# A change to a kernel

A Trainium2 kernel in raw Bass. Each change is traced through the code before it is run; then its result is given, and at the end why.

## The inputs

From the reference program:

~~~python
kernel_name = 'mk_perceiver_d1_seqx_r4_0f7a23'
~~~

The reference program's inputs, by name, type and shape:

~~~text
x: float32 [8, 64, 256]
ctx_1024: float32 [8, 1601, 256]
mask_BxSxS2_bf0: bool [8, 64, 1601]
L0_xattn_Wq: float32 [256, 256]
L0_xattn_bq: float32 [256]
L0_xattn_Wk: float32 [256, 256]
L0_xattn_bk: float32 [256]
L0_xattn_Wv: float32 [256, 256]
L0_xattn_bv: float32 [256]
L0_xattn_Wo: float32 [256, 256]
L0_xattn_bo: float32 [256]
L0_attn_Wq: float32 [16, 16, 256]
L0_attn_bq: float32 [16, 16]
L0_attn_Wk: float32 [16, 16, 256]
L0_attn_bk: float32 [16, 16]
L0_attn_Wv: float32 [16, 16, 256]
L0_attn_bv: float32 [16, 16]
L0_attn_Wo: float32 [256, 256]
L0_attn_bo: float32 [256]
L0_ffn_W_r: float32 [256, 256]
L0_ffn_W_k: float32 [256, 256]
L0_ffn_W_v: float32 [256, 256]
L0_ffn_mu_r: float32 [256]
L0_ffn_mu_k: float32 [256]
~~~

## The kernel

This version passes the check below. Parts that the changes do not touch are left out, as marked.

~~~python
import concourse.bass as bass
from concourse import mybir
from contextlib import ExitStack
F32 = mybir.dt.float32
F32R = mybir.dt.float32r
BF16 = mybir.dt.bfloat16
I32 = mybir.dt.int32
U8 = mybir.dt.uint8
ALU = mybir.AluOpType
ACT = mybir.ActivationFunctionType
AX = mybir.AxisListType
P = 128
C_ID, C_PAIR, C_HEAD, C_SIDE = 0, 128, 160, 168
CONSTS = 176
class Ring:
    def __init__(self, banks, filled, freed, per_batch=0):
        self.banks, self.filled, self.freed = banks, filled, freed
        self.n, self.turns = len(banks), per_batch // len(banks)
    def bank(self, u):
        return self.banks[u % self.n]
    def count(self, u, batch):
        return batch * self.turns + u // self.n if self.turns else u // self.n
    def wait_free(self, eng, u, batch=0):
        if u >= self.n:
            eng.wait_ge(self.freed[u % self.n], self.count(u, batch))
    def wait_filled(self, eng, u, batch=0):
        eng.wait_ge(self.filled[u % self.n], self.count(u, batch) + 1)
    def last_fills(self, us):
        last = {}
        for u in us:
            last[u % self.n] = u
        return [(n, u // self.n + 1) for n, u in last.items()]
    def wait_taken(self, eng, us, batch=0):
        for n, count in self.last_fills(us):
            eng.wait_ge(self.freed[n], batch * self.turns + count if self.turns else count)
def perceiver_layer(
    nc, x, ctx, mask, Wq, bq, Wk, bk, Wv, bv, Wo, bo,
    sWq, sbq, sWk, sbk, sWv, sbv, sWo, sbo, fWr, fWk, fWv, mu_r, mu_k, consts, out,
):
    B, LQ, D = x.shape
    LK = ctx.shape[1]
    H = 16
    DK = D // H
    DH = D // P
    G = H // 2
    PAIR = 2 * DK
    KT = -(-LK // P)
    KTAIL = LK - (KT - 1) * P
    KPAD = KT * P
    CH = 402
    NCH = 4
    KS = NCH * CH
    T = B * LQ
    TJ = T // P
    LAST = B - 1
    QSCALE = -1.0 / DK ** 0.5
    MASKED = 2.0 ** 60
    PADDED = 2.0 ** 100
    EPS = 1e-5
    RSQRT_SEED = 0x5F3759DF
    assert T % P == 0 and KS >= LK and CH % 2 == 0 and 2 * LQ == P
    PT_TILES = [range(0, 2), range(2, 6), range(6, 10), range(10, 13)]
    LAST_PT = len(PT_TILES) - 1
    NV = NC = (KT + 1) // 2
    NK = DH * NCH
    NW = 7
    def turns_of(*turns):
        return [[(item.rstrip("0123456789"), int(item.lstrip("PVCKWYXQ"))) for item in turn.split()] for turn in turns]
    WORK = turns_of(
# ... lines 70 to 78 left out
    WORK_LAST = turns_of(
# ... lines 80 to 88 left out
    EARLY = TJ - 1
    def uses(work):
        order = [("P", g, n) if kind == "P" else (kind, n) for g in range(G) for kind, n in work[g]]
        return {item: n for n, item in enumerate(order)}
    USE, USE_LAST = uses(WORK), uses(WORK_LAST)
    PER = len(USE)
    PIECES = [range(0, 4), range(4, 8), range(8, 12), range(12, KT)]
    XQ = {item: n for n, item in enumerate([("X", 0), ("X", 1), ("Q", 0), ("Q", 1)])}
    FIRST = [("C", n) for n in range(NC)] + [("K", n) for n in range(NK)]
    FUSE = {item: n for n, item in enumerate(FIRST)}
    BASE = len(FIRST)
    STAGES = ["Y", "X", "QK", "V", "S0", "S1", "T0", "T1", "O", "OT", "Y2", "X3", "F", "FV"]
    SKEW = [0, 1, 2, 3]
    TAIL = sorted(((n, j) for n in range(len(STAGES)) for j in range(TJ) if j >= EARLY or n >= 3),
                  key=lambda nj: (nj[0] + SKEW[nj[1]], nj[1]))
    TAIL = [(STAGES[n], j) for n, j in TAIL]
    TUSE = {item: n for n, item in enumerate(TAIL)}
    with ExitStack() as stack:
        def sb(name, shape, dt):
            return stack.enter_context(nc.sbuf_tensor(name, shape, dt))
        def sem(name):
            return stack.enter_context(nc.semaphore(name))
        context = sb("context", [P, KT, D], F32)
        ctxT_hi = sb("ctxT_hi", [P, DH, KPAD], F32R)
        ctxT_lo = sb("ctxT_lo", [P, DH, KPAD], F32R)
        keysT = sb("keysT", [P, 2, DH, KS], F32)
        k_stack = sb("k_stack", [3 * PAIR, G, KS], F32R)
        q_stack = sb("q_stack", [3 * PAIR, G, P], F32R)
        probs = sb("probs", [P, 2, KPAD], F32)
        probsT = sb("probsT", [P, 4, KT, P], F32)
        values = sb("values", [P, KT, D], F32)
        mask_b = sb("mask_b", [P, LK], U8)
        mask_add = sb("mask_add", [P, KS], BF16)
        wk_hi = sb("wk_hi", [P, DH, D], F32R)
# ... lines 123 to 136 left out
        precip = sb("precip", [P, 4], F32)
        pair_recip = sb("pair_recip", [P, 4, PAIR], F32)
        recipT = sb("recipT", [P, P], F32)
        prod = sb("prod", [P, 2, LQ], F32)
# ... lines 141 to 148 left out
        ident = cst[:, C_ID:C_ID + P]
        pair_mask = cst[:, C_PAIR:C_PAIR + PAIR]
        head_mask = cst[:, C_HEAD:C_HEAD + H // DH]
        side_mask = cst[:, C_SIDE:C_SIDE + 2]
        flat_pT = probsT[:, :, :, :].rearrange("p a b c -> p (a b c)")
        flat_p = probs[:, :, :].rearrange("p a b -> p (a b)")
        flat_v = values[:, :, :].rearrange("p a b -> p (a b)")
        flat_c = context[:, :, :].rearrange("p a b -> p (a b)")
        flat_k = keysT[:, :, :, :].rearrange("p a b c -> p (a b c)")
        def part(flat, at, *shape):
            size = 1
            for s in shape:
                size *= s
            v = flat[:, at:at + size]
            if len(shape) == 2:
                return v.rearrange("p (a b) -> p a b", b=shape[1])
            if len(shape) == 3:
                return v.rearrange("p (a b c) -> p a b c", b=shape[1], c=shape[2])
            return v.rearrange("p (a b c d) -> p a b c d", b=shape[1], c=shape[2], d=shape[3])
        xn = part(flat_p, 0, TJ, D)
        xnT = part(flat_p, TJ * D, DH, T)
        w_raw = part(flat_v, 0, 3, DH, D)
        q_pair = part(flat_pT, 2560, DH, B, 2, LQ)
        q_pair_hi = part(flat_c, 0, DH, B, 2, LQ)
        q_pair_lo = part(flat_pT, 4608, DH, B, 2, LQ)
        Q_LO_TILE = 4608 // (KT * P)
        score_banks = stack.enter_context(nc.psum_tensor("score_banks", [P, NCH, 512], F32))
        ring_banks = [stack.enter_context(nc.psum_tensor(f"ring{n}", [P, 512], F32)) for n in range(3)]
        pv_bank = stack.enter_context(nc.psum_tensor("pv_bank", [P, 512], F32))
        q_dram = nc.dram_tensor("q_pairs", (2, B, DH, P, P), F32, kind="Internal").ap()
        x_loaded = sem("x_loaded")
        w_loaded = [sem(f"w_loaded{n}") for n in range(3)]
        piece_loaded = [sem(f"piece_loaded{n}") for n in range(len(PIECES))]
        bias_loaded = sem("bias_loaded")
        small_loaded = sem("small_loaded")
        context_loaded = sem("context_loaded")
        mask_loaded = sem("mask_loaded")
        q_stored = sem("q_stored")
        q_first_loaded = sem("q_first_loaded")
        q_second_loaded = sem("q_second_loaded")
        stacked = [sem(f"stacked{g}") for g in range(G)]
        tail_w_loaded = sem("tail_w_loaded")
        out_stored = sem("out_stored")
        dve_step = sem("dve_step")
        act_step = sem("act_step")
        pads_ready = sem("pads_ready")
        xn_ready = sem("xn_ready")
        q_scale_ready = sem("q_scale_ready")
        q_pair_ready = sem("q_pair_ready")
        q_hi_ready = sem("q_hi_ready")
        q_lo_ready = sem("q_lo_ready")
        bo_added = sem("bo_added")
        w_hi_ready = sem("w_hi_ready")
# ... lines 202 to 213 left out
        ring = Ring(ring_banks, [sem(f"filled{n}") for n in range(3)], [sem(f"freed{n}") for n in range(3)], PER)
        xq = Ring([score_banks[:, n, :] for n in range(NCH)], [sem(f"xq_filled{n}") for n in range(4)], [sem(f"xq_freed{n}") for n in range(4)])
        tail_banks = [score_banks[:, n, :] for n in range(NCH)] + [r[:, :] for r in ring_banks] + [pv_bank[:, :]]
        tring = Ring(tail_banks, [sem(f"tfilled{n}") for n in range(8)], [sem(f"tfreed{n}") for n in range(8)])
        assert PER % 3 == 0
        def use(item, last=False):
            return BASE + (USE_LAST if last else USE)[item]
        w_nat = part(flat_k, 0, NW, DH, D)
        wT6 = part(flat_c, 0, 6, DH, D)
        wT1 = sb("wT1", [P, DH, D], F32)
        def wT(n):
            return wT6[:, n] if n < 6 else wT1
        W_Q, W_K, W_V, W_O, W_FR, W_FK, W_FV = range(NW)
        HH = H // DH
        VW = DK + 1
# ... lines 229 to 246 left out
        xn3_ready = sem("xn3_ready")
        scaled_ready = sem("scaled_ready")
        relu_ready = sem("relu_ready")
        ka_ready = sem("ka_ready")
        sum_ready = sem("sum_ready")
        def wait_qk(eng, j):
            if j < EARLY:
                ring.wait_taken(eng, [use(("QK", j), True)], LAST)
            else:
                tring.wait_taken(eng, [TUSE["QK", j]])
        max2 = sb("max2", [P, TJ, DH, HH], F32)
        recip2 = sb("recip2", [P, TJ, H], F32)
        SMALL = 16 * 10
        PADS = 3
        block = stack.enter_context(nc.Block())
        @block.sync
        def _(sp):
            sp.dma_start(xres[:, :, :], x.rearrange("(j b) q d -> (b q) j d", b=2)).then_inc(x_loaded, 16)
            sp.dma_start(cst[:, :], consts).then_inc(x_loaded, 16)
            def load_context(b):
                src = ctx[b] if type(b) is int else \
                    ctx.rearrange("b s d -> (b s d)")[bass.ds(b, LK * D)].rearrange("(s d) -> s d", d=D)
                sp.dma_start(context[:, 0:KT - 1, :],
                             src[0:(KT - 1) * P, :].rearrange("(t p) d -> p t d", p=P)).then_inc(context_loaded, 16)
                sp.dma_start(context[0:KTAIL, KT - 1, :], src[(KT - 1) * P:LK, :]).then_inc(context_loaded, 16)
            def load_mask(b):
                for h2 in range(2):
                    src = mask[b] if type(b) is int else \
                        mask.rearrange("b q s -> (b q s)")[bass.ds(b, LQ * LK)].rearrange("(q s) -> q s", s=LK)
                    sp.dma_start(mask_b[h2 * LQ:(h2 + 1) * LQ, :], src).then_inc(mask_loaded, 16)
            def load_q(b, second):
                for n, which in enumerate((0, 1, 0)):
                    src = q_dram[which, b, second] if type(b) is int else \
                        q_dram.rearrange("w b h r c -> (w b h r c)")[bass.ds(b + (which * B * DH + second) * P * P, P * P)]\
                        .rearrange("(r c) -> r c", c=P)
                    sp.dma_start(q_stack[n * PAIR:(n + 1) * PAIR, second * 4:second * 4 + 4, :].bitcast(F32),
                                 src.rearrange("(p r) c -> r p c", p=4))\
                      .then_inc(q_second_loaded if second else q_first_loaded, 16)
            def stack_keys(half):
                for p in range(4):
                    g = 4 * half + p
                    for n, which in enumerate((0, 0, 1)):
                        sp.dma_start(k_stack[n * PAIR:(n + 1) * PAIR, g, :].bitcast(F32),
                                     keysT[p * PAIR:(p + 1) * PAIR, which, half, :])\
                          .then_inc(stacked[g], 16)
            def load_piece(n):
                tiles = PIECES[n]
                full = min(tiles[-1] + 1, KT - 1)
                if full > tiles[0]:
                    sp.dma_start(context[:, tiles[0]:full, :],
                                 ctx[0, tiles[0] * P:full * P, :].rearrange("(t p) d -> p t d", p=P)).then_inc(piece_loaded[n], 16)
                if full <= tiles[-1]:
                    sp.dma_start(context[0:KTAIL, KT - 1, :], ctx[0, (KT - 1) * P:LK, :]).then_inc(piece_loaded[n], 16)
            def load_w(n, w):
                sp.dma_start(w_raw[:, n], w.rearrange("(t p) n -> p t n", p=P)).then_inc(w_loaded[n], 16)
            def store_q(lo, hi):
                for which, src in enumerate((q_pair_hi, q_pair_lo)):
                    for half in range(DH):
                        sp.dma_start(q_dram[which, lo:hi, half].rearrange("b r c -> r b c"),
                                     src[:, half, lo:hi].rearrange("p b a q -> p b (a q)")).then_inc(q_stored, 16)
            for n in range(2):
                load_piece(n)
            load_w(1, Wk)
            load_w(0, Wq)
            for n in range(2, len(PIECES)):
                load_piece(n)
            load_w(2, Wv)
            load_mask(0)
            sp.wait_ge(q_hi_ready, 1)
            sp.wait_ge(q_lo_ready, 1)
            store_q(0, 1)
            sp.wait_ge(q_stored, 64)
            load_q(0, 0)
            ring.wait_taken(sp, [FUSE["K", n] for n in range(NCH)])
            stack_keys(0)
            load_q(0, 1)
            sp.wait_ge(q_hi_ready, 2)
            sp.wait_ge(q_lo_ready, 3)
            store_q(1, B)
            sp.wait_ge(q_stored, 128)
            load_context(1)
            ring.wait_taken(sp, [FUSE["K", NCH + n] for n in range(NCH)])
            stack_keys(1)
            def body(b, more):
                def known(v):
                    return v if type(v) is int else sp.snap(v)
                in_loop = type(b) is not int
                mask_at = known((b + 1) * (LQ * LK) if in_loop else b + 1)
                q_at = known((b + 1) * (DH * P * P) if in_loop else b + 1)
                context_at = known((b + 2) * (LK * D) if in_loop else b + 2)
                made = known(b + 1)
                half_scored, scored = known(b * G + G // 2), known(b * G + G)
                turns = known(b * ring.turns)
                transposed = known(turns + (use(("C", NC - 1)) // 3 + 1))
                projected = [[(n, known(turns + c)) for n, c in ring.last_fills([use(("K", half * NCH + n)) for n in range(NCH)])]
                             for half in range(DH)]
                sp.wait_ge(mask_ready, made)
                sp.nop(nofuse=True)
                load_mask(mask_at)
                sp.wait_ge(scores_ready, half_scored)
                sp.nop(nofuse=True)
                load_q(q_at, 0)
                if more:
                    sp.wait_ge(ring.filled[use(("C", NC - 1)) % 3], transposed)
                    sp.nop(nofuse=True)
                    load_context(context_at)
                for n, count in projected[0]:
                    sp.wait_ge(ring.freed[n], count)
                    sp.nop(nofuse=True)
                stack_keys(0)
                sp.wait_ge(scores_ready, scored)
                sp.nop(nofuse=True)
                load_q(q_at, 1)
                for n, count in projected[1]:
                    sp.wait_ge(ring.freed[n], count)
                    sp.nop(nofuse=True)
                stack_keys(1)
            with sp.Fori(0, LAST - 1) as b:
                body(b, True)
            body(LAST - 1, False)
            for g in range(G):
                sp.wait_ge(stacked[g], 48 * B)
            for n, w in enumerate((sWq, sWk, sWv, sWo, fWr, fWk, fWv)):
                w = w.rearrange("h d e -> (h d) e") if len(w.shape) == 3 else w
                sp.dma_start(w_nat[:, n], w.rearrange("(t p) n -> p t n", p=P)).then_inc(tail_w_loaded, 16)
            out_t = out.rearrange("(j b) q d -> (b q) j d", b=2)
            for j in range(TJ):
                sp.wait_ge(sum_ready, j + 1)
                sp.dma_start(out_t[:, j, :], xres[:, j, :]).then_inc(out_stored, 16)
            sp.wait_ge(out_stored, 16 * TJ)
        @block.gpsimd
        def _(pool):
            for n, v in enumerate((bq, bk)):
                pool.dma_start(cols[:, n, :], v.rearrange("(t p) -> p t", p=P),
                               allow_slow_non_contiguous=True).then_inc(bias_loaded, 16)
            pool.memset(ctxT_hi[:, :, LK:KPAD].bitcast(F32), 0.0).then_inc(pads_ready, 1)
            pool.memset(ctxT_lo[:, :, LK:KPAD].bitcast(F32), 0.0).then_inc(pads_ready, 1)
            pool.memset(mask_add[:, LK:KS], PADDED).then_inc(pads_ready, 1)
            for n in range(2):
                pool.dma_start(bv_row[:, n, :], bv.rearrange("(a n) -> a n", a=1).broadcast_to([P, D]))\
                    .then_inc(small_loaded, 16)
            pool.dma_start(bo_row[:, :], bo.rearrange("(a n) -> a n", a=1).broadcast_to([P, D])).then_inc(small_loaded, 16)
            pool.dma_start(wo[:, :, :], Wo.rearrange("(t p) n -> p t n", p=P)).then_inc(small_loaded, 16)
            for n, v in enumerate((sbq, sbk, sbv)):
                pool.dma_start(sbv_col[:, n, :], v.rearrange("h d -> (h d)").rearrange("(t p) -> p t", p=P),
                               allow_slow_non_contiguous=True)\
                    .then_inc(small_loaded, 16)
            pool.dma_start(sbo_row[:, :], sbo.rearrange("(a n) -> a n", a=1).broadcast_to([P, D]))\
                .then_inc(small_loaded, 16)
            for n, v in enumerate((mu_r, mu_k)):
                pool.dma_start(mus[:, n, 0, :], v.rearrange("(t p) -> p t", p=P),
                               allow_slow_non_contiguous=True).then_inc(small_loaded, 16)
            pool.wait_ge(w_hi_ready, 2)
            nc.gpsimd.tensor_tensor(wv_lo[:, :, :], w_raw[:, 2], wv_hi[:, :, :], ALU.subtract).then_inc(wv_ready, 1)
            pool.wait_ge(small_loaded, SMALL)
            pool.wait_ge(xn_ready, TJ)
            for j in range(TJ):
                nc.gpsimd.tensor_tensor(xres[:, j, :], xres[:, j, :], bo_row[:, :], ALU.add).then_inc(bo_added, 1)
            def add_bias(j):
                pool.wait_ge(xn2_ready, j + 1)
                nc.gpsimd.tensor_tensor(xres[:, j, :], xres[:, j, :], sbo_row[:, :], ALU.add).then_inc(bias_added, 1)
            for j in range(EARLY):
                add_bias(j)
            pool.wait_ge(pv_free, 2 * B + 1)
            for j in range(TJ):
                wait_qk(pool, j)
                if j >= 2:
                    tring.wait_filled(pool, TUSE["S1", j - 2])
                for b2 in range(2):
                    nc.gpsimd.tensor_tensor(
                        k2_diag[:, (j % 2) * 4 + 2 + b2],
                        k2T[:, j, 1, b2 * LQ:(b2 + 1) * LQ].unsqueeze(1).broadcast_to([P, HH, LQ]),
                        head_mask.unsqueeze(2).broadcast_to([P, HH, LQ]), ALU.mult).then_inc(diag_ready[1], 1)
                if j == 1:
                    add_bias(TJ - 1)
        @block.scalar
        def _(act):
            def copy(dst, src):
                return nc.scalar.activation(dst, src, ACT.Copy)
            def context_hi(n, u, b):
                tiles = min(2, KT - 2 * n)
                width = P * tiles if n < NC - 1 else KTAIL
                ring.wait_filled(act, u, b)
                src = ring.bank(u)[:, :].rearrange("p (t k) -> p t k", t=DH)[:, :, 0:width]
                copy(ctxT_hi[:, :, 2 * n * P:2 * n * P + width], src).then_inc(hi_ready, 1)
            def keys_hi(n, u, b, first=False):
                half, c = divmod(n, NCH)
                ring.wait_filled(act, u, b)
                if c == 0 and not first:
                    for g in range(4 * half, 4 * half + 4):
                        act.wait_ge(stacked[g], (b + 1) * 48)
                nc.scalar.activation(keysT[:, 0, half, c * CH:(c + 1) * CH].bitcast(F32R), ring.bank(u)[:, 0:CH],
                                     ACT.Identity, bias=cols[:, 1, half:half + 1]).then_inc(hi_ready, 1)
            def exps(b, g):
                s = b * G + g
                act.wait_ge(masked_ready, s + 1)
                nc.scalar.activation(probs[:, g % 2, 0:KS], probs[:, g % 2, 0:KS], ACT.Exp,
                                     bias=xmin[:, g % 2:g % 2 + 1], scale=-1.0,
                                     accum_out=psums[:, g:g + 1]).then_inc(probs_ready, 1)
            def take_qk(j, bank, freed):
                for n, dst in enumerate((q2T, k2T)):
                    for half in range(DH):
                        at = (n * DH + half) * P
                        last = nc.scalar.activation(dst[:, j, half], bank[:, at:at + P], ACT.Identity,
                                                    bias=sbv_col[:, n, half:half + 1])
                last.then_inc(freed, 1)
            for n in range(NC):
                context_hi(n, FUSE["C", n], 0)
                if n == 2:
                    for half in range(DH):
                        xq.wait_filled(act, XQ["X", half])
                        copy(xnT[:, half, :], xq.bank(XQ["X", half])).then_inc(xq.freed[XQ["X", half]], 1)
                if n == 3:
                    for i, hi in ((1, wk_hi), (2, wv_hi)):
                        act.wait_ge(w_loaded[i], 16)
                        copy(hi[:, :, :], w_raw[:, i]).then_inc(w_hi_ready, 1)
                if n == NC - 1:
                    act.wait_ge(q_scale_ready, 1)
                    for half in range(DH):
                        xq.wait_filled(act, XQ["Q", half])
                        for h2 in range(2):
                            last = nc.scalar.activation(
                                q_pair[:, half, :, h2, :], xq.bank(XQ["Q", half]).rearrange("p (b q) -> p b q", q=LQ),
                                ACT.Identity, bias=q_bias[:, half, h2:h2 + 1], scale=q_scale[:, h2:h2 + 1])
                        last.then_inc(xq.freed[XQ["Q", half]], 1)
            xq.wait_taken(act, [XQ["Q", half] for half in range(DH)])
            for lo, hi in ((0, 1), (1, B)):
                copy(q_pair_hi[:, :, lo:hi].rearrange("p t b a q -> p t (b a q)").bitcast(F32R),
                     q_pair[:, :, lo:hi].rearrange("p t b a q -> p t (b a q)")).then_inc(q_hi_ready, 1)
                for n in range(6) if lo == 0 else range(6, NK):
                    keys_hi(n, FUSE["K", n], 0, first=True)
            exps(0, 0)
            def body(b, last):
                for g in range(G):
                    if g == Q_LO_TILE:
                        act.wait_ge(q_stored, 128)
                    for kind, n in (WORK_LAST if last else WORK)[g]:
                        u = use(("P", g, n) if kind == "P" else (kind, n), last)
                        if kind == "P":
                            ring.wait_filled(act, u, b)
                            bank, tiles = ring.bank(u), PT_TILES[n]
                            done = copy(probsT[:, g % 4, tiles[0]:tiles[-1] + 1, :],
                                        bank[:, 0:len(tiles) * P].rearrange("p (t c) -> p t c", c=P))
                            if g % 4 == 3 and n == LAST_PT:
                                done = copy(recipT[:, :], bank[:, 3 * P:4 * P])
                            done.then_inc(ring.freed[u % 3], 1)
                        if kind == "P" and n == LAST_PT and g < G - 1:
                            exps(b, g + 1)
                        elif kind == "P" and n == LAST_PT and not last:
                            exps(b + 1, 0)
                        if kind == "C":
                            context_hi(n, u, b)
                        if kind == "W":
                            ring.wait_filled(act, u, b)
                            copy(wT(n)[:, :, :], ring.bank(u)[:, :].rearrange("p (t d) -> p t d", t=DH))\
                                .then_inc(ring.freed[u % 3], 1)
                        if kind == "K":
                            keys_hi(n, u, b)
                        if kind == "X":
                            ring.wait_filled(act, u, b)
                            nc.scalar.activation(xnT2[:, n].rearrange("p t c -> p (t c)"), ring.bank(u)[:, 0:D], ACT.Copy)\
                                .then_inc(ring.freed[u % 3], 1)
                        if kind == "QK":
                            ring.wait_filled(act, u, b)
                            take_qk(n, ring.bank(u), ring.freed[u % 3])
            with act.Fori(0, LAST) as b:
                body(b, False)
            body(LAST, True)
            act.wait_ge(pv_free, 2 * B + 1)
            for stage, j in TAIL:
                u = TUSE[stage, j]
                if stage in ("Y", "O", "Y2", "FV"):
                    continue
                tring.wait_filled(act, u)
                bank, freed = tring.bank(u), tring.freed[u % tring.n]
                if stage == "X":
# ... lines 523 to 532 left out
                elif stage in ("S0", "S1"):
                    half = int(stage[1])
                    tring.wait_taken(act, [u])
                    rows = p2[:, (j % 2) * 2 + half]
                    nc.scalar.activation(rows, rows, ACT.Exp, scale=DK ** -0.5).then_inc(p2_ready[half], 1)
                elif stage in ("T0", "T1"):
                    if j >= 2:
                        tring.wait_filled(act, TUSE["O", j - 2])
                    copy(p2T[:, (j % 2) * 2 + int(stage[1])], bank[:, :].rearrange("p (g c) -> p g c", c=P))                        .then_inc(freed, 1)
                elif stage == "OT":
                    for half in range(DH):
# ... lines 544 to 552 left out
                elif stage == "F":
                    keys = kaT[:, j].rearrange("p t c -> p (t c)")
                    nc.scalar.activation(keys, bank[:, 0:D], ACT.Relu).then_inc(relu_ready, 1)
                    nc.scalar.activation(gate[:, j], bank[:, D:2 * D], ACT.Tanh, scale=0.5).then_inc(freed, 1)
                    act.wait_ge(relu_ready, j + 1)
                    nc.scalar.activation(keys, keys, ACT.Square).then_inc(ka_ready, 1)
        @block.vector
        def _(dve):
            steps = [0]
            def link(ins):
                steps[0] += 1
                ins.then_inc(dve_step, 1)
                dve.wait_ge(dve_step, steps[0])
            def layernorm(tiles, dst, ready):
                j0, n = tiles[0], len(tiles)
                for j in tiles:
                    last = nc.vector.bn_stats(stats[:, j, :], xres[:, j, :])
# ... lines 570 to 588 left out
                for j in tiles:
                    nc.vector.tensor_scalar(dst[:, j, :], xres[:, j, :], mv[:, j, 0:1], rstd[:, j:j + 1],
                                            ALU.subtract, ALU.mult).then_inc(ready, 1)
            def add_projection(j, bank, freed):
                nc.vector.tensor_tensor(xres[:, j, :], bank[:, 0:D], xres[:, j, :], ALU.add).then_inc(freed, 1)
# ... lines 594 to 601 left out
            def make_mask(b):
                dve.wait_ge(mask_loaded, (b + 1) * 32)
                nc.vector.tensor_scalar(mask_add[:, 0:LK], mask_b[:, :], MASKED, None, ALU.mult).then_inc(mask_ready, 1)
                dve.wait_ge(mask_ready, b + 1)
            def context_lo(n, u, b, at):
                tiles = min(2, KT - 2 * n)
                width = P * tiles if n < NC - 1 else KTAIL
                dve.wait_ge(hi_ready, at)
                src = ring.bank(u)[:, :].rearrange("p (t k) -> p t k", t=DH)[:, :, 0:width]
                nc.vector.tensor_tensor(ctxT_lo[:, :, 2 * n * P:2 * n * P + width], src,
                                        ctxT_hi[:, :, 2 * n * P:2 * n * P + width], ALU.subtract)\
                    .then_inc(ring.freed[u % 3], 1)
            def keys_lo(n, u, b, at):
                half, c = divmod(n, NCH)
                dve.wait_ge(hi_ready, at)
                nc.vector.scalar_tensor_tensor(
                    out=keysT[:, 1, half, c * CH:(c + 1) * CH].bitcast(F32R), in0=ring.bank(u)[:, 0:CH],
                    scalar=cols[:, 1, half:half + 1], in1=keysT[:, 0, half, c * CH:(c + 1) * CH],
                    op0=ALU.add, op1=ALU.subtract).then_inc(ring.freed[u % 3], 1)
            def mask_scores(b, g):
                dve.wait_ge(scores_ready, b * G + g + 1)
                dve.nop(nofuse=True)
                nc.vector.tensor_tensor_reduce(
                    out=probs[:, g % 2, 0:KS].rearrange("p (n c) -> p n c", n=NCH),
                    in0=score_banks[:, :, 0:CH], in1=mask_add[:, :].rearrange("p (n c) -> p n c", n=NCH),
                    scale=1.0, scalar=3.0e38, op0=ALU.add, op1=ALU.min,
                    accum_out=xmin[:, g % 2:g % 2 + 1]).then_inc(masked_ready, 1)
            HI = NC + NK
            def q_lo(step, half, lo, hi):
                dve.wait_ge(q_hi_ready, step)
                flat = [v[:, half, lo:hi].rearrange("p b a q -> p (b a q)") for v in (q_pair, q_pair_hi, q_pair_lo)]
                return nc.vector.tensor_tensor(flat[2].bitcast(F32R), flat[0], flat[1], ALU.subtract)
# ... lines 634 to 638 left out
            q_lo(1, 0, 0, 1)
            q_lo(1, 1, 0, 1).then_inc(q_lo_ready, 1)
            nc.vector.memset(probs[:, :, KS:KPAD], 0.0).then_inc(pv_free, 1)
            for n in range(NK):
# ... lines 643 to 646 left out
                if n >= NK - 2:
                    q_lo(2, n - (NK - 2), 1, B).then_inc(q_lo_ready, 1)
            dve.wait_ge(pv_free, 1)
            mask_scores(0, 0)
            dve.wait_ge(small_loaded, SMALL)
            nc.vector.tensor_scalar(mus[:, :, 1, :], mus[:, :, 0, :], -1.0, 1.0, ALU.mult, ALU.add)
            def body(b, last):
                made = 0
                for g in range(G):
                    if g < G - 1:
                        mask_scores(b, g + 1)
                    elif not last:
                        make_mask(b + 1)
                        mask_scores(b + 1, 0)
                    for kind, n in (WORK_LAST if last else WORK)[g]:
                        u = use(("P", g, n) if kind == "P" else (kind, n), last)
                        if kind == "V":
                            ring.wait_filled(dve, u, b)
                            tiles = min(2, KT - 2 * n)
                            nc.vector.tensor_tensor(
                                values[:, 2 * n:2 * n + tiles, :],
                                ring.bank(u)[:, 0:tiles * D].rearrange("p (t d) -> p t d", d=D),
                                bv_row[:, 0:tiles, :], ALU.add).then_inc(ring.freed[u % 3], 1)
                        elif kind in "CK":
                            made += 1
                            (context_lo if kind == "C" else keys_lo)(n, u, b, (b + 1) * HI + made)
                        elif kind == "Y":
                            if n == 0:
                                dve.wait_ge(bo_added, TJ)
                                dve.wait_ge(tail_w_loaded, 16 * NW)
                            ring.wait_filled(dve, u, b)
                            add_projection(n, ring.bank(u), ring.freed[u % 3])
                            if n == EARLY - 1:
                                ring.wait_taken(dve, [use(("Y", j), last) for j in range(EARLY)], b)
                                layernorm(range(EARLY), xn2, xn2_ready)
                    if g % 4 == 2:
                        h = 2 * b + g // 4
                        dve.wait_ge(probs_ready, b * G + g + 2)
                        nc.vector.reciprocal(precip[:, :], psums[:, g - 2:g + 2]).then_inc(recip_step, 1)
                        dve.wait_ge(recip_step, h + 1)
                        nc.vector.tensor_tensor(
                            pair_recip[:, :, :], precip[:, :].unsqueeze(2).broadcast_to([P, 4, PAIR]),
                            pair_mask.unsqueeze(1).broadcast_to([P, 4, PAIR]), ALU.mult).then_inc(pair_recip_ready, 1)
                    if g % 4 == 3:
                        h = 2 * b + g // 4
                        dve.wait_ge(pv_ready, h + 1)
                        nc.vector.tensor_tensor(prod[:, :, :].rearrange("p h q -> p (h q)"), pv_bank[:, 0:P],
                                                recipT[:, :], ALU.mult).then_inc(prod_ready, 1)
                        dve.wait_ge(prod_ready, h + 1)
                        at = b * LQ
                        dst = attnT[:, g // 4, at:at + LQ] if type(b) is int else attnT[:, g // 4, bass.ds(at, LQ)]
                        nc.vector.tensor_tensor(dst, prod[:, 0, :], prod[:, 1, :], ALU.add).then_inc(pv_free, 1)
# ... lines 699 to 761 left out
        def _(pe):
            def transposes(dst, srcs):
                for n, src in enumerate(srcs):
                    rows, width = src.shape[0], src.shape[1]
                    last = nc.tensor.transpose(dst[0:width, n * P:n * P + rows], src, ident[0:rows, 0:rows])
                return last
            def accumulate(dst, terms):
                for n, (a, c) in enumerate(terms):
                    last = nc.tensor.matmul(dst, a, c, start=(n == 0), stop=(n == len(terms) - 1))
                return last
            def three_passes(dst, terms):
                terms = [t for ah, al, bh, bl in terms for t in ((ah, bh), (al, bh), (ah, bl))]
                for n, (a, c) in enumerate(terms):
                    last = nc.tensor.matmul(dst, a, c, start=(n == 0), stop=(n == len(terms) - 1))
                return last
            def context_transposes(n, u, b, wait):
                ring.wait_free(pe, u, b)
                if wait is None:
                    for i, tiles in enumerate(PIECES):
                        if 2 * n in tiles or min(2 * n + 1, KT - 1) in tiles:
                            pe.wait_ge(piece_loaded[i], 16)
                elif n == 0:
                    pe.wait_ge(context_loaded, wait)
                bank = ring.bank(u)
                for half in range(DH):
                    for t in range(2 * n, min(2 * n + 2, KT)):
                        rows = P if t < KT - 1 else KTAIL
                        at = half * 2 * P + (t - 2 * n) * P
                        last = nc.tensor.transpose(bank[:, at:at + rows],
                                                   context[0:rows, t, half * P:(half + 1) * P], ident[0:rows, 0:rows])
                last.then_inc(ring.filled[u % 3], 1)
            def project_keys(n, u, b, first):
                half, c = divmod(n, NCH)
                ring.wait_free(pe, u, b)
                cs = slice(half * P, (half + 1) * P)
                ks = slice(c * CH, (c + 1) * CH)
                three_passes(ring.bank(u)[:, 0:CH],
                             [(wk_hi[:, t, cs], wk_lo[:, t, cs], ctxT_hi[:, t, ks], ctxT_lo[:, t, ks])
                              for t in range(DH)]).then_inc(ring.filled[u % 3], 1)
            def project_values(n, u, b):
                ring.wait_free(pe, u, b)
                for i, t in enumerate(range(2 * n, min(2 * n + 2, KT))):
                    ks = slice(t * P, (t + 1) * P)
                    last = three_passes(ring.bank(u)[:, i * D:(i + 1) * D],
                                        [(ctxT_hi[:, d, ks], ctxT_lo[:, d, ks], wv_hi[:, d, :], wv_lo[:, d, :])
                                         for d in range(DH)])
                last.then_inc(ring.filled[u % 3], 1)
            def project_output(j, bank, w):
                return accumulate(bank[:, 0:D], [(attnT[:, t, j * P:(j + 1) * P], w[:, t, :]) for t in range(DH)])
            def transpose_tokens(j, bank):
                return transposes(bank, [xn2[:, j, half * P:(half + 1) * P] for half in range(DH)])
            def project_qk(j, bank):
                for n, w in enumerate((W_Q, W_K)):
                    for half in range(DH):
                        at = (n * DH + half) * P
                        last = accumulate(bank[:, at:at + P], [(wT(w)[:, t, half * P:(half + 1) * P], xnT2[:, j, t])
                                                               for t in range(DH)])
                return last
            def scores(b, g):
                if type(b) is not int or b * G + g > 0:
                    pe.wait_ge(masked_ready, b * G + g)
                if g % 4 == 0:
                    pe.wait_ge(q_second_loaded if g else q_first_loaded, (b + 1) * 48)
                pe.wait_ge(stacked[g], (b + 1) * 48)
                for c in range(NCH):
                    last = nc.tensor.matmul(score_banks[:, c, 0:CH], q_stack[:, g, :],
                                            k_stack[:, g, c * CH:(c + 1) * CH], start=True, stop=True)
                last.then_inc(scores_ready, 1)
            for n in range(NC):
                if n == 3:
                    for half in range(DH):
                        pe.wait_ge(xn_ready, TJ)
                        transposes(xq.bank(XQ["X", half]), [xn[:, j, half * P:(half + 1) * P] for j in range(TJ)])\
                            .then_inc(xq.filled[XQ["X", half]], 1)
                context_transposes(n, FUSE["C", n], 0, None)
                if n == NC - 1:
                    xq.wait_taken(pe, [XQ["X", half] for half in range(DH)])
# ... lines 839 to 843 left out
            pe.wait_ge(pads_ready, PADS)
            ring.wait_taken(pe, [FUSE["C", n] for n in range(NC)])
            for n in range(NK):
                project_keys(n, FUSE["K", n], 0, True)
            xq.wait_taken(pe, [XQ["Q", half] for half in range(DH)])
            scores(0, 0)
            pe.wait_ge(wv_ready, 1)
            def body(b, last_batch):
                for g in range(G):
                    if g < G - 1:
                        scores(b, g + 1)
                    elif not last_batch:
                        scores(b + 1, 0)
                    for kind, n in (WORK_LAST if last_batch else WORK)[g]:
                        u = use(("P", g, n) if kind == "P" else (kind, n), last_batch)
                        if kind == "P":
                            if n == 0:
                                pe.wait_ge(probs_ready, b * G + g + 1)
                            ring.wait_free(pe, u, b)
                            srcs = [probs[:, g % 2, t * P:(t + 1) * P] for t in PT_TILES[n]]
                            if g % 4 == 3 and n == LAST_PT:
                                pe.wait_ge(pair_recip_ready, 2 * b + g // 4 + 1)
                                srcs.append(pair_recip[:, :, :].rearrange("p a b -> p (a b)"))
                            transposes(ring.bank(u), srcs).then_inc(ring.filled[u % 3], 1)
                            continue
                        if kind == "V":
                            project_values(n, u, b)
                        elif kind == "C":
                            context_transposes(n, u, b, (b + 1) * 32)
                        elif kind == "W":
                            ring.wait_free(pe, u, b)
                            if n == 0:
                                pe.wait_ge(tail_w_loaded, 16 * NW)
                            for half in range(DH):
                                for t in range(DH):
                                    at = half * D + t * P
                                    last = nc.tensor.transpose(ring.bank(u)[:, at:at + P],
                                                               w_nat[:, n, t, half * P:(half + 1) * P], ident)
                            last.then_inc(ring.filled[u % 3], 1)
                        elif kind == "Y":
                            ring.wait_free(pe, u, b)
                            project_output(n, ring.bank(u), wo).then_inc(ring.filled[u % 3], 1)
                        elif kind == "X":
                            ring.wait_free(pe, u, b)
                            pe.wait_ge(xn2_ready, n + 1)
                            transpose_tokens(n, ring.bank(u)).then_inc(ring.filled[u % 3], 1)
                        elif kind == "QK":
                            ring.wait_taken(pe, [use((k, m), True) for k, m in (("X", n), ("W", NW - 1))], b)
                            ring.wait_free(pe, u, b)
                            project_qk(n, ring.bank(u)).then_inc(ring.filled[u % 3], 1)
                        else:
                            if n == 0:
                                ring.wait_taken(pe, [use(("C", m)) for m in range(NC)], b)
                            project_keys(n, u, b, False)
                    if g % 4 == 3:
                        need = [use(("P", i, f), last_batch) for i in range(g - 3, g + 1) for f in range(len(PT_TILES))]
                        if g == 3:
                            need = [use(("V", n), last_batch) for n in range(NV)] + need
                        pe.wait_ge(pv_free, 2 * b + g // 4 + 1)
                        ring.wait_taken(pe, need, b)
                        for t in range(KT):
                            for p in range(4):
                                ch = (g - 3 + p) * PAIR
                                last = nc.tensor.matmul(pv_bank[p * PAIR:(p + 1) * PAIR, 0:P],
                                                        values[:, t, ch:ch + PAIR], probsT[:, p, t, :],
                                                        start=(t == 0), stop=(t == KT - 1))
                        last.then_inc(pv_ready, 1)
            with pe.Fori(0, LAST) as b:
                body(b, False)
            body(LAST, True)
            ring.wait_taken(pe, [use(("P", G - 1, f), True) for f in range(len(PT_TILES))] + [use(("QK", EARLY - 1), True)], LAST)
            pe.wait_ge(masked_ready, B * G)
            pe.wait_ge(pv_free, 2 * B + 1)
# ... lines 917 to 976 left out
_INS = ["x", "ctx_1024", "mask_BxSxS2_bf0",
# ... lines 978 to 982 left out
def shape_constants(np):
    c = np.zeros((P, CONSTS), np.float32)
    row = np.arange(P)
    c[:, C_ID:C_ID + P] = np.eye(P, dtype=np.float32)
    c[:, C_PAIR:C_PAIR + 32] = (row[:, None] // 64) == (np.arange(32)[None, :] // 16)
    c[:, C_HEAD:C_HEAD + 8] = (row[:, None] // 16) == np.arange(8)[None, :]
    c[:, C_SIDE:C_SIDE + 2] = (row[:, None] // 16) % 2 == np.arange(2)[None, :]
    return c
def kernel(**inputs):
# ... lines 992 to 997 left out
    for name in _INS:
        a = _np.ascontiguousarray(inputs[name])
        arrays[f"in_{name}_dram"] = a
        args.append(nc.dram_tensor(f"in_{name}_dram", a.shape, _mybir.dt.from_np(a.dtype), kind="ExternalInput").ap())
    a = shape_constants(_np)
    arrays["in_consts_dram"] = a
    args.append(nc.dram_tensor("in_consts_dram", a.shape, _mybir.dt.from_np(a.dtype), kind="ExternalInput").ap())
    args.append(nc.dram_tensor("out_0_dram", (8, 64, 256), _mybir.dt.float32, kind="ExternalOutput").ap())
# ... lines 1006 to 1009 left out
~~~

## The check

Each version is built for the chip and then run in the instruction-level simulator with its race detector on. The run must end, and the outputs must be finite and agree with the reference within bounds. A version can fail by a data race, a semaphore race, a deadlock, NaN or inf, wrong values, a read of memory that it has not written, or a refusal by the build. The simulator fills memory that was never written with NaN and refuses most reads of bytes that still belong to an earlier tile.

## Change 1, to the kernel above

~~~diff
--- before.py
+++ after.py
@@ -183,7 +183,9 @@
         small_loaded = sem("small_loaded")
         context_loaded = sem("context_loaded")
         mask_loaded = sem("mask_loaded")
-        q_stored = sem("q_stored")
+        q_hi_stored = sem("q_hi_stored")
+        q_lo_stored = sem("q_lo_stored")
+        q0_stored = sem("q0_stored")
         q_first_loaded = sem("q_first_loaded")
         q_second_loaded = sem("q_second_loaded")
         stacked = [sem(f"stacked{g}") for g in range(G)]
@@ -256,6 +258,14 @@
                 tring.wait_taken(eng, [TUSE["QK", j]])
         max2 = sb("max2", [P, TJ, DH, HH], F32)
         recip2 = sb("recip2", [P, TJ, H], F32)
+        def load_context(eng, b):
+            src = ctx[b] if type(b) is int else \
+                ctx.rearrange("b s d -> (b s d)")[bass.ds(b, LK * D)].rearrange("(s d) -> s d", d=D)
+            eng.dma_start(context[:, 0:KT - 1, :],
+                          src[0:(KT - 1) * P, :].rearrange("(t p) d -> p t d", p=P)).then_inc(context_loaded, 16)
+            eng.dma_start(context[0:KTAIL, KT - 1, :], src[(KT - 1) * P:LK, :]).then_inc(context_loaded, 16)
+        def stackings(g, b):
+            return (b + 1) * 48 + (48 if g == 1 else 0)
         SMALL = 16 * 10
         PADS = 3
         block = stack.enter_context(nc.Block())
@@ -263,27 +273,22 @@
         def _(sp):
             sp.dma_start(xres[:, :, :], x.rearrange("(j b) q d -> (b q) j d", b=2)).then_inc(x_loaded, 16)
             sp.dma_start(cst[:, :], consts).then_inc(x_loaded, 16)
-            def load_context(b):
-                src = ctx[b] if type(b) is int else \
-                    ctx.rearrange("b s d -> (b s d)")[bass.ds(b, LK * D)].rearrange("(s d) -> s d", d=D)
-                sp.dma_start(context[:, 0:KT - 1, :],
-                             src[0:(KT - 1) * P, :].rearrange("(t p) d -> p t d", p=P)).then_inc(context_loaded, 16)
-                sp.dma_start(context[0:KTAIL, KT - 1, :], src[(KT - 1) * P:LK, :]).then_inc(context_loaded, 16)
             def load_mask(b):
                 for h2 in range(2):
                     src = mask[b] if type(b) is int else \
                         mask.rearrange("b q s -> (b q s)")[bass.ds(b, LQ * LK)].rearrange("(q s) -> q s", s=LK)
                     sp.dma_start(mask_b[h2 * LQ:(h2 + 1) * LQ, :], src).then_inc(mask_loaded, 16)
-            def load_q(b, second):
+            def load_q(b, second, pairs=range(4), loaded=None):
                 for n, which in enumerate((0, 1, 0)):
                     src = q_dram[which, b, second] if type(b) is int else \
                         q_dram.rearrange("w b h r c -> (w b h r c)")[bass.ds(b + (which * B * DH + second) * P * P, P * P)]\
                         .rearrange("(r c) -> r c", c=P)
-                    sp.dma_start(q_stack[n * PAIR:(n + 1) * PAIR, second * 4:second * 4 + 4, :].bitcast(F32),
-                                 src.rearrange("(p r) c -> r p c", p=4))\
-                      .then_inc(q_second_loaded if second else q_first_loaded, 16)
-            def stack_keys(half):
-                for p in range(4):
+                    g = second * 4 + pairs[0]
+                    sp.dma_start(q_stack[n * PAIR:(n + 1) * PAIR, g:g + len(pairs), :].bitcast(F32),
+                                 src.rearrange("(p r) c -> r p c", p=4)[:, pairs[0]:pairs[-1] + 1])\
+                      .then_inc(loaded or (q_second_loaded if second else q_first_loaded), 16)
+            def stack_keys(half, pairs=range(4)):
+                for p in pairs:
                     g = 4 * half + p
                     for n, which in enumerate((0, 0, 1)):
                         sp.dma_start(k_stack[n * PAIR:(n + 1) * PAIR, g, :].bitcast(F32),
@@ -299,11 +304,6 @@
                     sp.dma_start(context[0:KTAIL, KT - 1, :], ctx[0, (KT - 1) * P:LK, :]).then_inc(piece_loaded[n], 16)
             def load_w(n, w):
                 sp.dma_start(w_raw[:, n], w.rearrange("(t p) n -> p t n", p=P)).then_inc(w_loaded[n], 16)
-            def store_q(lo, hi):
-                for which, src in enumerate((q_pair_hi, q_pair_lo)):
-                    for half in range(DH):
-                        sp.dma_start(q_dram[which, lo:hi, half].rearrange("b r c -> r b c"),
-                                     src[:, half, lo:hi].rearrange("p b a q -> p b (a q)")).then_inc(q_stored, 16)
             for n in range(2):
                 load_piece(n)
             load_w(1, Wk)
@@ -314,19 +314,25 @@
             load_mask(0)
             sp.wait_ge(q_hi_ready, 1)
             sp.wait_ge(q_lo_ready, 1)
-            store_q(0, 1)
-            sp.wait_ge(q_stored, 64)
-            load_q(0, 0)
+            for n, src in enumerate((q_pair_hi, q_pair_lo, q_pair_hi)):
+                sp.dma_start(q_stack[n * PAIR:(n + 1) * PAIR, 0, :].bitcast(F32),
+                             src[0:PAIR, 0, 0].rearrange("p a q -> p (a q)")).then_inc(q_first_loaded, 16)
+            for which, src in enumerate((q_pair_hi, q_pair_lo)):
+                sp.dma_start(q_dram[which, 0].rearrange("h r c -> r h c"),
+                             src[:, :, 0].rearrange("p h a q -> p h (a q)")).then_inc(q0_stored, 16)
             ring.wait_taken(sp, [FUSE["K", n] for n in range(NCH)])
-            stack_keys(0)
+            stack_keys(0, range(0, 1))
+            sp.wait_ge(q0_stored, 32)
+            load_q(0, 0, range(1, 4), stacked[1])
+            stack_keys(0, range(1, 4))
+            sp.wait_ge(q_hi_stored, 32)
+            sp.wait_ge(q_lo_ready, 3)
+            sp.wait_ge(q_first_loaded, 48)
+            load_context(sp, 1)
+            ring.wait_taken(sp, [FUSE["K", NCH + n] for n in range(NCH)])
             load_q(0, 1)
-            sp.wait_ge(q_hi_ready, 2)
-            sp.wait_ge(q_lo_ready, 3)
-            store_q(1, B)
-            sp.wait_ge(q_stored, 128)
-            load_context(1)
-            ring.wait_taken(sp, [FUSE["K", NCH + n] for n in range(NCH)])
             stack_keys(1)
+            sp.wait_ge(q_lo_stored, 32)
             def body(b, more):
                 def known(v):
                     return v if type(v) is int else sp.snap(v)
@@ -349,7 +355,7 @@
                 if more:
                     sp.wait_ge(ring.filled[use(("C", NC - 1)) % 3], transposed)
                     sp.nop(nofuse=True)
-                    load_context(context_at)
+                    load_context(sp, context_at)
                 for n, count in projected[0]:
                     sp.wait_ge(ring.freed[n], count)
                     sp.nop(nofuse=True)
@@ -365,7 +371,7 @@
                 body(b, True)
             body(LAST - 1, False)
             for g in range(G):
-                sp.wait_ge(stacked[g], 48 * B)
+                sp.wait_ge(stacked[g], stackings(g, LAST))
             for n, w in enumerate((sWq, sWk, sWv, sWo, fWr, fWk, fWv)):
                 w = w.rearrange("h d e -> (h d) e") if len(w.shape) == 3 else w
                 sp.dma_start(w_nat[:, n], w.rearrange("(t p) n -> p t n", p=P)).then_inc(tail_w_loaded, 16)
@@ -398,6 +404,11 @@
                                allow_slow_non_contiguous=True).then_inc(small_loaded, 16)
             pool.wait_ge(w_hi_ready, 2)
             nc.gpsimd.tensor_tensor(wv_lo[:, :, :], w_raw[:, 2], wv_hi[:, :, :], ALU.subtract).then_inc(wv_ready, 1)
+            for which, (src, ready, count) in enumerate(((q_pair_hi, q_hi_ready, 2), (q_pair_lo, q_lo_ready, 3))):
+                pool.wait_ge(ready, count)
+                for half in range(DH):
+                    pool.dma_start(q_dram[which, 1:B, half].rearrange("b r c -> r b c"),
+                                   src[:, half, 1:B].rearrange("p b a q -> p b (a q)")).then_inc((q_hi_stored, q_lo_stored)[which], 16)
             pool.wait_ge(small_loaded, SMALL)
             pool.wait_ge(xn_ready, TJ)
             for j in range(TJ):
@@ -434,7 +445,7 @@
                 ring.wait_filled(act, u, b)
                 if c == 0 and not first:
                     for g in range(4 * half, 4 * half + 4):
-                        act.wait_ge(stacked[g], (b + 1) * 48)
+                        act.wait_ge(stacked[g], stackings(g, b))
                 nc.scalar.activation(keysT[:, 0, half, c * CH:(c + 1) * CH].bitcast(F32R), ring.bank(u)[:, 0:CH],
                                      ACT.Identity, bias=cols[:, 1, half:half + 1]).then_inc(hi_ready, 1)
             def exps(b, g):
@@ -479,7 +490,7 @@
             def body(b, last):
                 for g in range(G):
                     if g == Q_LO_TILE:
-                        act.wait_ge(q_stored, 128)
+                        act.wait_ge(q_lo_stored, 32)
                     for kind, n in (WORK_LAST if last else WORK)[g]:
                         u = use(("P", g, n) if kind == "P" else (kind, n), last)
                         if kind == "P":
@@ -822,7 +833,7 @@
                     pe.wait_ge(masked_ready, b * G + g)
                 if g % 4 == 0:
                     pe.wait_ge(q_second_loaded if g else q_first_loaded, (b + 1) * 48)
-                pe.wait_ge(stacked[g], (b + 1) * 48)
+                pe.wait_ge(stacked[g], stackings(g, b))
                 for c in range(NCH):
                     last = nc.tensor.matmul(score_banks[:, c, 0:CH], q_stack[:, g, :],
                                             k_stack[:, g, c * CH:(c + 1) * CH], start=True, stop=True)
~~~

### Trace

1. The hunks in the diff's order.
- Semaphores: `q_stored` is replaced by `q_hi_stored`, `q_lo_stored` and `q0_stored`, two more in all.
- New outer helpers: `load_context(eng, b)` and `stackings(g, b)`, the latter adding 48 for g == 1.
- SP helpers: the old `load_context` goes. `load_q` gains `pairs` and `loaded`, and `stack_keys` gains `pairs`.
- SP: `store_q` is removed.
- SP prologue: direct SBUF copies fill q_stack pair 0, batch 0 is stored to q_dram in two DMAs, pairs 1 to 3 are loaded with `stacked[1]`, and `load_q(0, 1)` moves later.
- SP body: `load_context(sp, context_at)`.
- SP tail: the stacked waits use `stackings(g, LAST)`.
- Pool: it stores batches 1 to 7 of q_pair_hi and q_pair_lo.
- ScalarE: `keys_hi` waits on `stackings`, and the g == 2 wait moves to `q_lo_stored`.
- TensorE: `scores` waits on `stackings(g, b)`.

2. Does the direct copy put the same bytes in q_stack as before? The old path stored row r of half 0 and read it by `"(p r) c -> r p c", p=4`, so pair 0 is rows 0 to 31. The new source `src[0:PAIR, 0, 0]` is partitions 0 to 31, half 0, batch 0, of shape [32, 2, 64], flattened to [32, 128]. The destination `q_stack[n * PAIR:(n + 1) * PAIR, 0, :]` is [32, 128] at partitions 0, 32 and 64. The order hi, lo, hi equals the old `(0, 1, 0)`. Partitions come from dim 0 on both sides and dtypes are F32 on both, so nothing is cast on the SP queue. Same bytes.

3. Are the sources ready? SP first waits `q_hi_ready` >= 1 and `q_lo_ready` >= 1. ScalarE's first increment follows the copy of batch 0 over both halves. VectorE's increment sits on `q_lo(1, 1, 0, 1)`, issued after `q_lo(1, 0, 0, 1)` on the same in-order engine. These are the old guards of `store_q(0, 1)`, and the direct copies and the batch 0 stores read only batch 0.

4. Batch 0 store: `q_dram[which, 0]` is [2, 128, 128], rearranged to [128, 2, 128]. The source `src[:, :, 0]` is [128, 2, 2, 64], giving [128, 2, 128]. Two DMAs give 32 on `q0_stored`, and `wait_ge(q0_stored, 32)` precedes both `load_q(0, 0, range(1, 4), ...)` and `load_q(0, 1)`. The full count means the data has landed. Can ScalarE's write of `q_pair_hi[:, :, 1:B]` collide with this read? The read covers floats 0 to 127 and 1024 to 1151, and the write covers 128 to 1023 and 1152 to 2047. They are disjoint, and the old half 1 read lay in the same hole.

5. Partial load: g = 0 + 1 = 1, the destination is q_stack groups 1 to 3, and the source slice is `[:, 1:4]`, both [32, 3, 128]. `stack_keys(0, range(0, 1))` then `range(1, 4)` covers all four pairs. Default calls in the loop slice `[:, 0:4]`. The register-offset source is already sliced after rearranging in `load_context`, so that form is not new.

6. `stacked[1]` in batch 0 receives 3 x 16 from the queries and 3 x 16 from keys, 96 in all. `stackings(1, 0)` is 96. Could a smaller wait be met by a mixture of the two? No wait on it asks less than 96, so every meeting needs all six DMAs. Batch 1 asks 144, and its three DMAs take 96 to 144. In a middle trip, b = 4, the wait is 288 = 96 + 4 x 48. For b = 7 it is 432, and SP's tail asks the same. Other groups ask 48 and 384 as before.

7. Who guards queries for pairs 2 and 3? Besides `masked_ready`, `scores(0, 2)` waits only `stacked[2]` >= 48. TensorE runs `scores(0, 1)` first, whose wait of 96 is on the same sequencer, so groups 1 to 3 of q_stack have landed. `scores(0, 0)` waits `q_first_loaded` >= 48, exactly the three direct copies, and `stacked[0]` >= 48. In batch 1 `load_q(q_at, 0)` brings `q_first_loaded` to 96, which equals (1 + 1) x 48. These counts leave no gap.

8. Can batch 1's increments of `stacked[1]` mingle with batch 0's? SP issues them after `scores_ready` >= 4 and after `projected[0]` is freed. Scores for group 1 followed TensorE's wait of 96, and those frees follow ScalarE's `keys_hi` waits of 96. The order of waits and increments is kept.

9. `load_context(sp, 1)` overwrites q_pair_hi, which lies in `flat_c`. Its readers are:
- the direct copies, closed by `wait_ge(q_first_loaded, 48)`;
- the batch 0 store, closed by `q0_stored` >= 32;
- Pool's stores, two DMAs for hi, closed by `q_hi_stored` >= 32;
- VectorE's `q_lo`, closed by `q_lo_ready` >= 3.
The removed `q_hi_ready` >= 2 is implied, since Pool waits for it before its first store. The old batch 0 context is also read by TensorE transposes. `ring.wait_taken(sp, [FUSE["K", n] ...])` stands before this load, and those fills come after all transposes. All readers are covered.

10. q_pair_lo lies at floats 4608 to 6655 of `flat_pT`. The constants fit KT = 13, so a probsT tile is 1664 floats and Q_LO_TILE is 2. ScalarE at g == 2 waits `q_lo_stored` >= 32, which covers only Pool's batches. What holds the overwrite behind SP's batch 0 reads? The direct lo copy is inside `q_first_loaded` 48, waited by TensorE. The batch 0 store is waited by SP before the partial load, whose completion TensorE needs in `scores(0, 1)`. TensorE's transposes of group 2 come later and signal `filled`, on which ScalarE waits before writing tile 2. The chain is closed without the old 128.

11. q_dram for batch 1: `load_q(q_at, 0)` at b = 0 reads batch 1. SP has passed `q_hi_stored` >= 32 and `q_lo_stored` >= 32 before the loop. Pool writes `1:B` only, so SP's early reads of batch 0 share no DRAM bytes with it. Each semaphore is fed by one queue.

12. Pool's neighbours: the stores follow the `wv_lo` subtraction, which increments `wv_ready` before any new wait. They precede the `small_loaded` wait and `bo_added`. Can this order cycle? `q_hi_ready` 2 comes after ScalarE's keys 0 to 5, and `q_lo_ready` 3 at VectorE's n = 7. Those need TensorE's `project_keys`, issued before `scores(0, 0)`, and ring frees by VectorE, none of which waits on SP's new waits or on `bo_added`. The small DMAs were issued earlier. VectorE wants `bo_added` only in item Y. Pool does not stall on its own stores. The DMAs [128, 7, 128] are F32 to F32 with contiguous rows, legal on that queue.

13. SP's later order: `load_q(0, 1)` and `stack_keys(1)` now follow Pool's hi stores. TensorE meets `scores(0, 4)` at g = 3, and nothing SP waits for in between needs g = 3. `ring.wait_taken` for keys 4 to 7 needs only VectorE's frees. `q_second_loaded` reaches 48 as asked. The last wait, `q_lo_stored`, depends on Pool alone. No cycle appears.

14. Names: the outer `load_context` is called only with `eng`. No printed line still uses `q_stored`; lines 202 to 213, 634 to 638, 643 to 646 and 839 to 843 are left out and are not guessed at. Printed and ring semaphores come to roughly 75, so two more stay below the 256 on the core, of which some are reserved. No buffer is added.

15. No fault was found. The riskiest new access is the context load over q_pair_hi, with reads on two queues; `sp.wait_ge(q_hi_stored, 32)` and `sp.wait_ge(q_first_loaded, 48)` close it, with `q0_stored` for the remaining store. Next is the doubled count on `stacked[1]`, closed by `stackings`. The version is expected to pass.

Verdict before the run: it passes the check (chance of passing: 90 in 100).

### Result

The version passed the check.

## Why change 1 passed

A near version failed with a semaphore race:

~~~text
SemaphoreRace: SP (I-91) waits for semaphore $112 q_stored >= 32, which can be met by Pool (I-320) (incremented it to 16), Pool (I-321) (incremented it to 32) and also by Pool (I-323) (incremented it to 48), Pool (I-324) (incremented it to 64): on hardware the wait may pass after either.
~~~

From that version to this one:

~~~diff
--- before.py
+++ after.py
@@ -184,5 +184,6 @@
         context_loaded = sem("context_loaded")
         mask_loaded = sem("mask_loaded")
-        q_stored = sem("q_stored")
+        q_hi_stored = sem("q_hi_stored")
+        q_lo_stored = sem("q_lo_stored")
         q0_stored = sem("q0_stored")
         q_first_loaded = sem("q_first_loaded")
@@ -325,5 +326,5 @@
             load_q(0, 0, range(1, 4), stacked[1])
             stack_keys(0, range(1, 4))
-            sp.wait_ge(q_stored, 32)
+            sp.wait_ge(q_hi_stored, 32)
             sp.wait_ge(q_lo_ready, 3)
             sp.wait_ge(q_first_loaded, 48)
@@ -332,5 +333,5 @@
             load_q(0, 1)
             stack_keys(1)
-            sp.wait_ge(q_stored, 64)
+            sp.wait_ge(q_lo_stored, 32)
             def body(b, more):
                 def known(v):
@@ -408,5 +409,5 @@
                 for half in range(DH):
                     pool.dma_start(q_dram[which, 1:B, half].rearrange("b r c -> r b c"),
-                                   src[:, half, 1:B].rearrange("p b a q -> p b (a q)")).then_inc(q_stored, 16)
+                                   src[:, half, 1:B].rearrange("p b a q -> p b (a q)")).then_inc((q_hi_stored, q_lo_stored)[which], 16)
             pool.wait_ge(small_loaded, SMALL)
             pool.wait_ge(xn_ready, TJ)
@@ -490,5 +491,5 @@
                 for g in range(G):
                     if g == Q_LO_TILE:
-                        act.wait_ge(q_stored, 64)
+                        act.wait_ge(q_lo_stored, 32)
                     for kind, n in (WORK_LAST if last else WORK)[g]:
                         u = use(("P", g, n) if kind == "P" else (kind, n), last)
~~~

SP's `load_context(sp, 1)` overwrites `q_pair_hi`, which lies in `flat_c`. Pool's two hi stores of batches 1 to 7 may still be reading those bytes. The line that holds it is `sp.wait_ge(q_hi_stored, 32)`. Only the two hi stores increment that semaphore, 16 each, so 32 is its whole total and means that both have finished.

In the near version all four Pool stores incremented one `q_stored`, and SP waited for 32 of 64. The message says that this wait can be met by I-320 and I-321, or also by I-323 and I-324. From the Pool loop, the first two are likely the hi stores and the last two the lo stores. Issue order does not settle it: the Trainium skill's page "DMA: Bandwidth & Descriptors" says that completion is not FIFO per issuing engine, and that two DMAs in flight on one semaphore can fill each other's count. SP's neighbouring wait `q_lo_ready` >= 3 orders VectorE's write of the lo data, not Pool's hi reads.

The change picks `(q_hi_stored, q_lo_stored)[which]`, so each partial count becomes a full one. `stacked[1]`, which mixes query and key DMAs, is safe too: the smallest wait on it is 96, all six increments of batch 0, and SP issues batch 1's increments only after TensorE's and ScalarE's waits of 96 (step 8).

On a chip. No chip run of this version is shown, and a pass in the simulator leaves that open.

The trace in hindsight. The forecast was right. Step 9 decided it: it lists the readers of `q_pair_hi` and closes Pool's stores with `q_hi_stored` >= 32, two DMAs of 16. Step 6 did the same for `stacked[1]`; 96, 144, 288 and 432 recount correctly, as do floats 0 to 127 and 1024 to 1151 in step 4 and 4608 to 6655 in step 10. Steps 9 and 11 never ask what one shared count would have allowed, which is what the near run shows. The pass settles, for the checker, the order behind the removed `q_stored` 128 in step 10 and the cycle doubt in steps 12 and 13. Step 14 leaves the unprinted lines open. Its "roughly 75" is near the 70 semaphores whose declarations are printed, rings included; those declared in the left-out lines, such as `hi_ready` and `pv_free`, come on top.

To carry over. When DMA stores move to another queue and a wait needs only some of them, check that every increment the awaited count leaves out is ordered after the wait or after the increments it counts; otherwise a later store can stand in for an earlier one.
